# A change to a kernel

A Trainium2 kernel in raw Bass. Each change is traced through the code before it is run; then its result is given, and at the end why.

## The inputs

From the reference program:

~~~python
kernel_name = 'mk_perceiver_d1_seqx_r4_2cc050'
~~~

The reference program's inputs, by name, type and shape:

~~~text
x: float32 [128, 32, 256]
ctx_1024: float32 [128, 257, 256]
L0_xattn_w_sim: float32 [768]
L0_xattn_b_sim: float32 [1]
L0_xattn_W_qv: float32 [1024, 256]
L0_xattn_b_qv: float32 [256]
L0_attn_A: float32 [256, 16, 16]
L0_attn_Bp: float32 [256, 16]
L0_attn_Cp: float32 [256, 16]
L0_attn_Dp: float32 [256]
L0_attn_Wg: float32 [256, 256]
L0_attn_bg: float32 [256]
L0_attn_gamma: float32 [256]
L0_attn_beta: float32 [256]
L0_ffn_fast_b: float32 [16, 16]
L0_ffn_w_fc: float32 [1024, 256]
L0_ffn_w_proj: float32 [256, 1024]
L0_ffn_u: float32 [1024, 16]
L0_ffn_v: float32 [16, 256]
L0_ffn_gate: float32 []
~~~

## The kernel

This version passes the check below. Parts that the changes do not touch are left out, as marked.

~~~python
from contextlib import ExitStack
import numpy as np
import concourse.bass as bass
from concourse import mybir
F32 = mybir.dt.float32
F32R = mybir.dt.float32r
ALU = mybir.AluOpType
ACT = mybir.ActivationFunctionType
AX = mybir.AxisListType
P = 128
EPS = 1e-5
def at_least(eng, sem, count):
    if isinstance(count, int) and count <= 0:
        return
    eng.wait_ge(sem, count)
def known(eng, count):
    return count if isinstance(count, int) else eng.snap(eng.to_reg(count))
def own_waits(eng, ident_made):
    eng.wait_ge(ident_made, 2)
def perceiver_layer(nc, x, ctx, w_sim, b_sim, W_qv, b_qv, A, Bp, Cp, Dp, Wg, bg, gamma, beta,
                    fast_b, w_fc, w_proj, u, v, gate, out):
    BATCH, L, D = x.shape
    J = ctx.shape[1]
    JT = (J - 1) // P
    KD = D // P
    NB = P // L
    GROUPS = BATCH // NB
    N = A.shape[1]
    HID = w_fc.shape[0]
    MT = HID // P
    RANK = u.shape[1]
    CQ = D // NB
    CH = 4
    TOK = CH * P
    CHUNKS = GROUPS // CH
    LAG = L - 1
# ... lines 37 to 39 left out
    gated_dram = nc.dram_tensor("gated_tokens", [BATCH * L, D], F32, kind="Internal").ap()
    scan_dram = nc.dram_tensor("scan_tokens", [BATCH * L, D], F32, kind="Internal").ap()
    SHIFTS = 8
    impulse_dram = nc.dram_tensor("impulse", [D, SHIFTS, 2 * L], F32, kind="Internal").ap()
    def row(vector):
        return vector.rearrange("(a n) -> a n", a=1)
    def everywhere(vector):
        return bass.AP(tensor=vector.tensor, offset=vector.offset, ap=[[0, P]] + [list(d) for d in vector.ap])
    with ExitStack() as whole:
        def sb(name, shape, dt=F32, scope=whole):
            return scope.enter_context(nc.sbuf_tensor(name, shape, dt))
        def ps(name, scope, shape=(P, 512)):
            return scope.enter_context(nc.psum_tensor(name, list(shape), F32))
        def sem(name):
            return whole.enter_context(nc.semaphore(name))
        resid = sb("resid", [P, GROUPS, D])
        scan_x = sb("scan_x", [P, BATCH, CQ])
        toeplitz = sb("toeplitz", [P, CQ, P])
# ... lines 58 to 98 left out
        def magnitudes(dve, scale, w, loaded):
            dve.wait_ge(loaded, 16)
            dve.tensor_reduce(scale, w, AX.X, ALU.add, apply_absolute_value=True).then_inc(sums_done, 1)
        def scales(dve, scale, width, columns, nth):
            dve.wait_ge(sums_done, nth)
            dve.tensor_scalar(scale, scale, 1.0 / width, 1e-5, ALU.mult, ALU.max).then_inc(scales_done, 1)
            dve.wait_ge(scales_done, nth)
            for i, half in enumerate((0.5, -0.5)):
                ins = dve.tensor_scalar(thresholds[:, i, columns], scale, half, None, ALU.mult)
            ins.then_inc(thresholds_done, 1)
        def ternary(dve, i, nth):
            w = fc_in[:, i, :] if i < MT else proj_in[:, i - MT, :]
            b = below[:, 0:D] if i < MT else below[:, :]
            dve.wait_ge(thresholds_done, nth)
            at_least(dve, ternary_done, i)
            dve.tensor_scalar(b, w, thresholds[:, 1, i:i + 1], None, ALU.is_lt).then_inc(below_done, 1)
            dve.wait_ge(below_done, i + 1)
            dve.scalar_tensor_tensor(out=w, in0=w, scalar=thresholds[:, 0, i:i + 1], in1=b,
                                     op0=ALU.is_gt, op1=ALU.subtract).then_inc(ternary_done, 1)
        def scan_load(sp, first_group, groups):
            for q in range(NB):
                rows = gated_dram[bass.ds(first_group * P, groups * P), :]
                src = bass.AP(tensor=rows.tensor, offset=rows.offset + q * CQ,
                              ap=[[D, L], [L * D, groups * NB], [1, CQ]])
                sp.dma_start(scan_x[q * L:(q + 1) * L, bass.ds(first_group * NB, groups * NB), :],
                             src).then_inc(scan_loaded, 16)
        with ExitStack() as one:
# ... lines 126 to 128 left out
            SQUARES = KD * N * N
# ... lines 130 to 148 left out
            bsim_all = sb("bsim_all", [P, 1], scope=s1)
            own_batch = sb("own_batch", [P, NB], scope=s1)
            hc = [sb(f"hc{p}", [P, D], scope=s1) for p in range(2)]
            hc_probT = [sb(f"hc_probT{p}", [P, 2, 2, P], scope=s1) for p in range(2)]
            hcwT = sb("hcwT", [P, KD, P], scope=s1)
            prob = [sb(f"prob{p}", [P, J], scope=s1) for p in range(2)]
            pick = sb("pick", [P, NB], scope=s1)
            hbT = sb("hbT", [P, KD, P], scope=s1)
            hcqT = sb("hcqT", [P, KD, P], scope=s1)
            hc_hi, hc_lo, hcq_hi, hcq_lo = (sb(n, [P, KD, P], F32R, scope=s1) for n in ("hc_hi", "hc_lo", "hcq_hi", "hcq_lo"))
            hb_hi, hb_lo, hq_hi, hq_lo = (sb(n, [P, KD, P], F32R, scope=s1) for n in ("hb_hi", "hb_lo", "hq_hi", "hq_lo"))
            z = sb("z", [P, D], scope=s1)
            zT = sb("zT", [P, KD, P], scope=s1)
            gate_in, dots = (y_in[:, i, :] for i in range(2))
            hq = xn[:, 0, :]
            gated = [sb(f"gated{p}", [P, D], scope=s1) for p in range(2)]
            bn1 = sb("bn1", [P, 6], scope=s1)
            mv1 = sb("mv1", [P, 2], scope=s1)
            ve1 = sb("ve1", [P, 1], scope=s1)
            rstd1 = sb("rstd1", [P, 1], scope=s1)
            bn2 = sb("bn2", [P, 6], scope=s1)
            mv2 = sb("mv2", [P, 2], scope=s1)
            ve2 = sb("ve2", [P, 1], scope=s1)
            rstd2 = sb("rstd2", [P, 1], scope=s1)
            nmr2 = sb("nmr2", [P, 1], scope=s1)
            s1_dot = [sb(f"s1_dot{p}", [P, 1], scope=s1) for p in range(2)]
            neg_max = sb("neg_max", [P, 1], scope=s1)
            row_sum = sb("row_sum", [P, 1], scope=s1)
            row_rec = sb("row_rec", [P, 1], scope=s1)
            best = sb("best", [P, 1], scope=s1)
            bestT = sb("bestT", [P, L], scope=s1)
            neg_top = sb("neg_top", [P, 1], scope=s1)
            top_e = sb("top_e", [P, 1], scope=s1)
            top_eT = sb("top_eT", [P, L], scope=s1)
            top_sum = sb("top_sum", [P, 1], scope=s1)
            top_rec = sb("top_rec", [P, 1], scope=s1)
            c_sb = sb("c_sb", [P, KD, N], scope=s1)
            d_sb = sb("d_sb", [P, KD], scope=s1)
            impulse = sb("impulse_sb", [P, KD, 2 * L], scope=s1)
            turn_ps = [ps(f"turn_ps{i}", s1) for i in range(2)]
            score_ps = ps("score_ps", s1)
            side_ps = ps("side_ps", s1)
            att_ps = ps("att_ps", s1)
            feat_ps = ps("feat_ps", s1)
            qv_ps = ps("qv_ps", s1)
            gate_ps = ps("gate_ps", s1)
            w1_ps = att_ps[:, 256:256 + D]
            gate_th = gate_ps[:, 256:256 + D]
            consts_loaded = sem("consts_loaded")
            w1_loaded = sem("w1_loaded")
            late_loaded = sem("late_loaded")
            states_in = sem("states_in")
            x_loaded = [sem(f"x_loaded{p}") for p in range(2)]
            ctx_loaded = [sem(f"ctx_loaded{p}") for p in range(2)]
            end_loaded = [sem(f"end_loaded{p}") for p in range(2)]
            masks_made = sem("masks_made")
            zeroed = sem("zeroed")
            wg_turned = sem("wg_turned")
            wgT_ready = sem("wgT_ready")
            ends_turned = sem("ends_turned")
            endsT_ready = sem("endsT_ready")
            bn1_done, mv1_done, ve1_done, rstd1_done = (sem(n) for n in ("bn1_done", "mv1_done", "ve1_done", "rstd1_done"))
            bn2_done, mv2_done, ve2_done, rstd2_done = (sem(n) for n in ("bn2_done", "mv2_done", "ve2_done", "rstd2_done"))
            hc_ready = sem("hc_ready")
            dot_done = sem("dot_done")
            w1_placed = sem("w1_placed")
            nmr2_done = sem("nmr2_done")
            bqv_added = sem("bqv_added")
            side_turned = sem("side_turned")
            side_copied = sem("side_copied")
            hcwT_ready = sem("hcwT_ready")
            ctx_turned = sem("ctx_turned")
            ctxT_copied = sem("ctxT_copied")
            end_placed = sem("end_placed")
            scored = sem("scored")
            neg_max_ready = sem("neg_max_ready")
            best_ready = sem("best_ready")
            bestT_ready = sem("bestT_ready")
            neg_top_ready = sem("neg_top_ready")
            exp_done = sem("exp_done")
            row_rec_ready = sem("row_rec_ready")
            prob_ready = sem("prob_ready")
            top_done = sem("top_done")
            top_rec_ready = sem("top_rec_ready")
            pick_ready = sem("pick_ready")
            pooled = sem("pooled")
            attended = sem("attended")
            hq_ready = sem("hq_ready")
            hb_ready = sem("hb_ready")
            hq_turned = sem("hq_turned")
            hcqT_ready = sem("hcqT_ready")
            hc_hi_ready, hc_lo_ready = sem("hc_hi_ready"), sem("hc_lo_ready")
            hb_hi_ready, hb_lo_ready = sem("hb_hi_ready"), sem("hb_lo_ready")
            hq_hi_ready, hq_lo_ready = sem("hq_hi_ready"), sem("hq_lo_ready")
            hcq_hi_ready, hcq_lo_ready = sem("hcq_hi_ready"), sem("hcq_lo_ready")
            wqv_hi_ready, wqv_lo_ready = sem("wqv_hi_ready"), sem("wqv_lo_ready")
            projected = sem("projected")
            x1_ready = sem("x1_ready")
            z_ready = sem("z_ready")
            beta_added = sem("beta_added")
            z_turned = sem("z_turned")
            zT_ready = sem("zT_ready")
            gate_summed = sem("gate_summed")
            gate_in_ready = sem("gate_in_ready")
            tanh_done = sem("tanh_done")
            gated_ready = sem("gated_ready")
            v_next_ready = sem("v_next_ready")
            state_kept = sem("state_kept")
            imp_dot = sem("imp_dot")
            imp_sum = sem("imp_sum")
            imp_first = sem("imp_first")
            impulse_ready = sem("impulse_ready")
            impulse_stored = sem("impulse_stored")
            CONSTS = 2
            LATE = 7
            STATE_LOADS = 3
            STATE_COUNTS = {1: (0,), 2: (1, 2), 3: (3, 4)}
            assert GROUPS - 2 + 1 == L - 1
            FIRST = 4
            def software_pipeline(eng, step):
                for i in range(FIRST):
                    step(i, 0, STATE_COUNTS.get(i, ()))
                with eng.Fori(FIRST // 2, GROUPS // 2 - 1) as pair:
                    for k in range(2):
                        step(pair * 2, k, (pair * 2 + k + 1,))
                for i in range(GROUPS - 2, GROUPS + 2):
                    step(i, 0, ())
            def stages(base, k):
                g = base + k
                if isinstance(g, int):
                    return g, g % 2, g < GROUPS, 1 <= g <= GROUPS, g >= 2
                return g, k, True, True, True
            def min_groups(g):
                return min(g, GROUPS) if isinstance(g, int) else g
            def sixteen(base, k, back):
                if isinstance(base, int):
                    return 16 * ((base + k - back) // 2 + 1)
                return base * 8 + 16 * ((k - back) // 2 + 1)
            block = one.enter_context(nc.Block())
            @block.sync
            def _(sp):
                def load_x(g, p):
                    sp.dma_start(resid[:, bass.ds(g, 1), :].rearrange("p a d -> p (a d)"),
                                 x_tok[bass.ds(g * P, P), :]).then_inc(x_loaded[p], 16)
                def load_ctx(g, p):
                    sp.dma_start(ctxn[p][:, :, :, :],
                                 ctx[bass.ds(g * NB, NB), 0:J - 1, :].rearrange("b (q t) d -> q b t d", t=JT)
                                 ).then_inc(ctx_loaded[p], 16)
                def load_end(g, p):
                    rows = ctx[bass.ds(g * NB, NB), J - 1, :]
                    src = bass.AP(tensor=rows.tensor, offset=rows.offset, ap=[[J * D, NB], [0, L], [1, D]])
                    sp.dma_start(ctx_end[p][:, :], src).then_inc(end_loaded[p], 16)
                load_x(0, 0)
                sp.dma_start(w1_all[:, :], everywhere(w_sim[0:D])).then_inc(w1_loaded, 16)
                sp.dma_start(bsim_all[:, :], everywhere(b_sim)).then_inc(w1_loaded, 16)
                load_ctx(0, 0)
                sp.dma_start(ends[:, :], ctx[:, J - 1, :]).then_inc(consts_loaded, 16)
                sp.dma_start(w23[:, :, :], bass.AP(tensor=w_sim.tensor, offset=D, ap=[[1, P], [D, 2], [P, KD]]),
                             allow_slow_non_contiguous=True).then_inc(consts_loaded, 16)
                load_end(0, 0)
                load_x(1, 1)
                load_ctx(1, 1)
                load_end(1, 1)
                sp.dma_start(wqv_raw, W_qv.rearrange("(k p) n -> p k n", p=P)).then_inc(late_loaded, 16)
                sp.dma_start(wg_in[:, :, :], Wg.rearrange("(k p) n -> p k n", p=P)).then_inc(late_loaded, 16)
                sp.dma_start(bqv_all[:, :], everywhere(b_qv)).then_inc(late_loaded, 16)
                sp.dma_start(bg_all[:, :], everywhere(bg)).then_inc(late_loaded, 16)
                sp.dma_start(beta_all[:, :], everywhere(beta)).then_inc(late_loaded, 16)
                sp.dma_start(gamma_all[:, :], everywhere(gamma)).then_inc(late_loaded, 16)
                sp.dma_start(d_sb[:, :], Dp.rearrange("(k p) -> p k", p=P),
                             allow_slow_non_contiguous=True).then_inc(late_loaded, 16)
                sp.dma_start(a_sb[:, :, :], A.rearrange("(k p) n m -> p k (n m)", p=P)).then_inc(states_in, 16)
                sp.dma_start(states[:, :, 0, :], Bp.rearrange("(k p) n -> p k n", p=P)).then_inc(states_in, 16)
                sp.dma_start(c_sb[:, :, :], Cp.rearrange("(k p) n -> p k n", p=P)).then_inc(states_in, 16)
                def step(base, k, _):
                    g, p, has_a, has_b, has_c = stages(base, k)
                    inside = not isinstance(g, int)
                    if inside or g + 2 < GROUPS:
                        at_least(sp, hc_ready, g + 1)
                        load_x(g + 2, p)
                        at_least(sp, attended, g + 1)
                        load_ctx(g + 2, p)
                        at_least(sp, hq_ready, g + 1)
                        load_end(g + 2, p)
                    if has_c:
                        at_least(sp, gated_ready, g - 1)
                        sp.dma_start(gated_dram[bass.ds((g - 2) * P, P), :], gated[p][:, :]
                                     ).then_inc(gated_stored[p], 16)
                for i in range(2):
                    step(i, 0, ())
                def scan_load_pair(base):
                    sp.wait_ge(gated_stored[0], base * 8 - 16)
                    sp.wait_ge(gated_stored[1], base * 8 - 16)
                    scan_load(sp, base - 4, 2)
                def body(base):
                    step(base, 0, ())
                    if not isinstance(base, int) or base >= 4:
                        scan_load_pair(base)
                    step(base, 1, ())
                body(2)
                with sp.Fori(FIRST // 2, GROUPS // 2 - 1) as pair:
                    body(pair * 2)
                def toeplitz_load(q):
                    for first in range(0, L, SHIFTS):
                        src = bass.AP(tensor=impulse_dram.tensor, offset=q * CQ * SHIFTS * 2 * L + LAG - first,
                                      ap=[[2 * L - 1, SHIFTS], [SHIFTS * 2 * L, CQ], [1, L]])
                        sp.dma_start(toeplitz[q * L + first:q * L + first + SHIFTS, :, q * L:(q + 1) * L], src
                                     ).then_inc(toeplitz_loaded, 16)
                step(GROUPS - 2, 0, ())
                scan_load_pair(GROUPS - 2)
                sp.wait_ge(impulse_ready, 1)
                for c in range(KD):
                    sp.dma_start(impulse_dram[c * P:(c + 1) * P, :, :],
                                 impulse[:, c, :].unsqueeze(1).broadcast_to([P, SHIFTS, 2 * L])).then_inc(impulse_stored, 16)
                sp.dma_start(fc_in[:, :, :], w_fc.rearrange("(m p) d -> p m d", p=P)).then_inc(fc_loaded, 16)
                sp.dma_start(proj_in[:, :, :], w_proj.rearrange("(k p) h -> p k h", p=P)).then_inc(proj_loaded, 16)
                sp.wait_ge(impulse_stored, 16 * KD)
                sp.wait_ge(zeroed, FIRST)
                toeplitz_load(0)
                toeplitz_load(1)
                step(GROUPS - 1, 0, ())
                scan_load_pair(GROUPS)
                toeplitz_load(2)
                toeplitz_load(3)
                step(GROUPS, 0, ())
                sp.wait_ge(scan_loaded, 16 * NB * (GROUPS // 2 - 1))
                sp.wait_ge(gated_stored[0], 16 * (GROUPS // 2))
                scan_load(sp, GROUPS - 2, 1)
                step(GROUPS + 1, 0, ())
            @block.tensor
            def _(pe):
                pe.wait_ge(ident_made, 2)
                def turn_context(g, p, b):
                    at_least(pe, ctxT_copied, g * 4 + b - 1)
                    for c in range(KD):
                        for t in range(JT):
                            mm = pe.transpose(turn_ps[b % 2][:, (c * JT + t) * P:(c * JT + t + 1) * P],
                                              ctxn[p][:, b, t, c * P:(c + 1) * P], ident[:, :])
                    mm.then_inc(ctx_turned, 1)
                def project(parts, row, first=False, last=False):
                    hi, lo = parts
                    for part, w in ((hi, wqv_hi), (hi, wqv_lo), (lo, wqv_hi)):
                        for c in range(KD):
                            mm = pe.matmul(qv_ps[:, 0:D], part[:, c, :], w[:, row * KD + c, :],
                                           start=(first and part is hi and w is wqv_hi and c == 0),
                                           stop=(last and part is lo and c == KD - 1))
                    return mm
                def step(base, k, _):
                    g, p, has_a, has_b, has_c = stages(base, k)
                    o = 1 - p
                    if has_a or has_b:
                        at_least(pe, side_copied, g)
                        if has_a:
                            at_least(pe, hc_ready, g + 1)
                            for c in range(KD):
                                mm = pe.transpose(side_ps[:, c * P:(c + 1) * P], hc[p][:, c * P:(c + 1) * P], ident[:, :])
                        if has_b:
                            at_least(pe, prob_ready, g)
                            for t in range(JT):
                                mm = pe.transpose(side_ps[:, 256 + t * P:256 + (t + 1) * P],
                                                  prob[o][:, t * P:(t + 1) * P], ident[:, :])
                        mm.then_inc(side_turned, 1)
                    if has_a:
                        at_least(pe, ctx_loaded[p], sixteen(base, k, 0))
                        turn_context(g, p, 0)
                        turn_context(g, p, 1)
                        if isinstance(g, int) and g == 0:
                            pe.wait_ge(consts_loaded, 16 * CONSTS)
                            for c in range(KD):
                                mm = pe.transpose(feat_ps[:, c * P:(c + 1) * P], ends[:, c * P:(c + 1) * P], ident[:, :])
                            mm.then_inc(ends_turned, 1)
                    if has_b:
                        if isinstance(g, int) and g == 1:
                            pe.wait_ge(endsT_ready, 1)
                        at_least(pe, pick_ready, g)
                        at_least(pe, hq_hi_ready, g - 1)
                        at_least(pe, hq_lo_ready, g - 1)
                        for c in range(KD):
                            mm = pe.matmul(feat_ps[:, 256 + c * NB:256 + (c + 1) * NB], hc[o][:, c * P:(c + 1) * P],
                                           pick[:, :], start=True, stop=True)
                        mm.then_inc(pooled, 1)
                        at_least(pe, side_copied, g + 1)
                        at_least(pe, hq_ready, g - 1)
                        at_least(pe, dot_done, min_groups(g + 1))
                        for t in range(JT):
                            for b in range(NB):
                                mm = pe.matmul(att_ps[b * L:(b + 1) * L, 0:D], hc_probT[p][:, 1, t, b * L:(b + 1) * L],
                                               ctxn[o][:, b, t, :], start=(t == 0), stop=(t == JT - 1))
                        mm.then_inc(attended, 1)
                    if has_a:
                        turn_context(g, p, 2)
                        turn_context(g, p, 3)
                    if has_c:
                        if isinstance(g, int) and g == 2:
                            pe.wait_ge(wgT_ready, 1)
                        at_least(pe, z_ready, g - 1)
                        for c in range(KD):
                            mm = pe.transpose(gate_ps[:, 256 + c * P:256 + (c + 1) * P], z[:, c * P:(c + 1) * P],
                                              ident[:, :])
                        mm.then_inc(z_turned, 1)
                    if has_b:
                        at_least(pe, hb_ready, g)
                        at_least(pe, hq_ready, g)
                        for c in range(KD):
                            mm = pe.transpose(feat_ps[:, c * P:(c + 1) * P], hq[:, c * P:(c + 1) * P], ident[:, :])
                        mm.then_inc(hq_turned, 1)
                        if isinstance(g, int) and g == 1:
                            pe.wait_ge(late_loaded, 16 * LATE)
                            for e in range(KD):
                                for c in range(KD):
                                    mm = pe.transpose(gate_ps[:, (c * KD + e) * P:(c * KD + e + 1) * P],
                                                      wg_in[:, e, c * P:(c + 1) * P], ident[:, :])
                            mm.then_inc(wg_turned, 1)
                            pe.wait_ge(wqv_lo_ready, 1)
                        at_least(pe, hc_hi_ready, g)
                        at_least(pe, hc_lo_ready, g)
                        at_least(pe, x1_ready, g - 1)
                        project((hc_hi, hc_lo), 0, first=True)
                    if has_a:
                        at_least(pe, ctxT_copied, g * 4 + 4)
                        at_least(pe, end_placed, g + 1)
                        at_least(pe, hcwT_ready, g + 1)
# ... lines 471 to 482 left out
                    if has_b:
# ... lines 484 to 491 left out
                        project((hcq_hi, hcq_lo), 2, last=True).then_inc(projected, 1)
                software_pipeline(pe, step)
            @block.scalar
            def _(act):
                act.wait_ge(w1_loaded, 16 * 2)
                act.copy(w1_ps, w1_all[:, :]).then_inc(w1_placed, 1)
                def step(base, k, _):
                    g, p, has_a, has_b, has_c = stages(base, k)
                    o = 1 - p
                    def turned_context(b):
                        at_least(act, ctx_turned, g * 4 + b + 1)
                        act.copy(ctxT[:, b, :, 0:J - 1], turn_ps[b % 2][:, :].rearrange("p (k j) -> p k j", k=KD)
                                 ).then_inc(ctxT_copied, 1)
# ... lines 505 to 509 left out
                    if has_a or has_b:
# ... lines 511 to 514 left out
                        at_least(act, attended, g - 2)
                        first, last = (0 if has_a else 1), (2 if has_b else 1)
                        act.copy(hc_probT[p][:, first:last, :, :],
                                 side_ps[:, first * 256:last * 256].rearrange("p (f k t) -> p f k t", f=last - first, k=2)
# ... lines 519 to 578 left out
                    if isinstance(g, int) and g == 0:
                        act.wait_ge(late_loaded, 16 * LATE)
                        act.copy(wqv_hi, wqv_raw).then_inc(wqv_hi_ready, 1)
                software_pipeline(act, step)
            @block.gpsimd
            def _(pool):
# ... lines 585 to 587 left out
                pool.wait_ge(ident_made, 1)
                pool.affine_select(out=ident[:, :], in_=ident[:, :], compare_op=ALU.not_equal, fill=1.0, base=0,
                                   pattern=[[-1, P]], channel_multiplier=1).then_inc(ident_made, 1)
                pool.wait_ge(masks_made, 1)
# ... lines 592 to 596 left out
                def inverse_deviation(dst, src, ready, made, count):
                    at_least(pool, ready, count)
                    pool.tensor_tensor(dst, src, neg_half[:, 0:1], ALU.pow).then_inc(made, 1)
                def state_product(count):
                    at_least(pool, state_kept, count)
                    state = states[:, :, bass.ds(count, 1), :].rearrange("p k a n -> p k (a n)")
                    pool.tensor_tensor(v_next[:, :, :, :],
                                       a_sb[:, :, :].rearrange("p k (n m) -> p k m n", n=N),
                                       state.unsqueeze(2).broadcast_to([P, KD, N, N]),
                                       ALU.mult).then_inc(v_next_ready, 1)
                def low_part(lo, full, hi, hi_ready, lo_ready, count):
                    at_least(pool, hi_ready, count)
                    at_least(pool, projected, count - 1)
                    pool.tensor_tensor(lo, full, hi.bitcast(F32), ALU.subtract).then_inc(lo_ready, 1)
                def add_bqv(g):
                    at_least(pool, hc_ready, g + 1)
                    r = resid[:, bass.ds(g, 1), :].rearrange("p a d -> p (a d)")
                    pool.tensor_tensor(r, r, bqv_all[:, :], ALU.add).then_inc(bqv_added, 1)
                def step(base, k, state_steps):
                    g, p, has_a, has_b, has_c = stages(base, k)
                    inside = not isinstance(g, int)
                    o = 1 - p
                    if has_a:
                        if not inside and g == 0:
                            pool.wait_ge(endsT_ready, 1)
                        at_least(pool, scored, g)
                        pool.tensor_copy(ctxT[:, :, :, J - 1],
                                         endsT[:, :, bass.ds(g * NB, NB)].rearrange("p k b -> p b k")
                                         ).then_inc(end_placed, 1)
                    if has_b:
                        low_part(hc_lo[:, :, :], hc_probT[o][:, 0, :, :], hc_hi[:, :, :], hc_hi_ready, hc_lo_ready, g)
                    if has_c:
                        at_least(pool, z_ready, g - 2)
                        inverse_deviation(rstd2[:, :], ve2[:, :], ve2_done, rstd2_done, g - 1)
                    if inside or g + 1 < GROUPS:
                        at_least(pool, hc_ready, g + 1)
                        inverse_deviation(rstd1[:, :], ve1[:, :], ve1_done, rstd1_done, g + 2)
                    if has_c:
                        at_least(pool, z_ready, g - 1)
                        r = resid[:, bass.ds(g - 2, 1), :].rearrange("p a d -> p (a d)")
                        pool.tensor_tensor(r, r, beta_all[:, :], ALU.add).then_inc(beta_added, 1)
                    if not inside and g == 1:
                        pool.wait_ge(states_in, 16 * STATE_LOADS)
                    for s in state_steps[:1]:
                        state_product(s)
                    if not inside and g == GROUPS - 2:
                        pool.wait_ge(state_kept, L - 1)
                        w = states[:, :, 0:L, :]
                        pool.tensor_tensor(w, w, c_sb[:, :, :].unsqueeze(2).broadcast_to([P, KD, L, N]), ALU.mult
                                           ).then_inc(imp_dot, 1)
                    if not inside and g == 0:
                        pool.wait_ge(late_loaded, 16 * LATE)
                        add_bqv(0)
                    if inside or g + 1 < GROUPS:
                        add_bqv(g + 1)
                    if has_b:
                        low_part(hb_lo[:, :, :], hbT[:, :, :], hb_hi[:, :, :], hb_hi_ready, hb_lo_ready, g)
                        low_part(hcq_lo[:, :, :], hcqT[:, :, :], hcq_hi[:, :, :], hcq_hi_ready, hcq_lo_ready, g)
                    for s in state_steps[1:]:
                        state_product(s)
                    if not inside and g < FIRST:
                        part = CQ // FIRST
                        pool.memset(toeplitz[:, g * part:(g + 1) * part, :], 0.0).then_inc(zeroed, 1)
                inverse_deviation(rstd1[:, :], ve1[:, :], ve1_done, rstd1_done, 1)
                pool.memset(impulse[:, :, :], 0.0)
                software_pipeline(pool, step)
            @block.vector
            def _(dve):
# ... lines 665 to 690 left out
                def state_sum(count):
                    at_least(dve, v_next_ready, count + 1)
                    dve.tensor_reduce(states[:, :, bass.ds(count + 1, 1), :].rearrange("p k a n -> p k (a n)"),
                                      v_next[:, :, :, :], AX.X, ALU.add).then_inc(state_kept, 1)
                def impulse_response():
                    dve.wait_ge(imp_dot, 1)
                    dve.wait_ge(zeroed, FIRST)
                    dve.tensor_reduce(impulse[:, :, LAG:LAG + L], states[:, :, 0:L, :], AX.X, ALU.add).then_inc(imp_sum, 1)
                    dve.wait_ge(imp_sum, 1)
                    dve.scalar_tensor_tensor(out=impulse[:, :, LAG], in0=d_sb[:, :], scalar=1.0, in1=impulse[:, :, LAG],
                                             op0=ALU.add, op1=ALU.add).then_inc(imp_first, 1)
                    dve.wait_ge(imp_first, 1)
                    dve.tensor_scalar(impulse[:, :, LAG:LAG + L], impulse[:, :, LAG:LAG + L], 0.5, None, ALU.mult).then_inc(impulse_ready, 1)
                def step(base, k, state_steps):
                    g, p, has_a, has_b, has_c = stages(base, k)
                    inside = not isinstance(g, int)
                    o = 1 - p
# ... lines 708 to 712 left out
                    if has_c:
# ... lines 714 to 728 left out
                        dve.tensor_scalar(ve2[:, :], mv2[:, 1:2], EPS, None, ALU.add).then_inc(ve2_done, 1)
                    if inside or g + 1 < GROUPS:
                        at_least(dve, x_loaded[o], sixteen(base, k, -1))
                        layer_norm1(g + 1, o, g + 1)
                    if has_c:
# ... lines 734 to 736 left out
                    if has_b:
# ... lines 738 to 744 left out
                        at_least(dve, attended, g)
                        at_least(dve, end_loaded[o], sixteen(base, k, 1))
                        at_least(dve, hq_turned, g - 1)
                        dve.scalar_tensor_tensor(out=hq[:, :], in0=ctx_end[o][:, :], scalar=prob[o][:, J - 1:J],
                                                 in1=att_ps[:, 0:D], op0=ALU.mult, op1=ALU.add).then_inc(hq_ready, 1)
                    if inside or g + 1 < GROUPS:
                        normalise1(g + 1, o, g + 1)
                    if has_b:
# ... lines 753 to 797 left out
                    if has_c:
                        at_least(dve, tanh_done, g - 1)
                        at_least(dve, gated_stored[p], sixteen(base, k, 4))
                        dve.scalar_tensor_tensor(out=gated[p][:, :], in0=gate_th, scalar=1.0, in1=z[:, :],
                                                 op0=ALU.add, op1=ALU.mult).then_inc(gated_ready, 1)
                    for s in state_steps[1:]:
                        state_sum(s)
                    if isinstance(g, int) and g == GROUPS - 2:
                        impulse_response()
                    if isinstance(g, int) and g == GROUPS:
                        magnitudes(dve, fc_scale[:, :], fc_in[:, :, :], fc_loaded)
                dve.wait_ge(x_loaded[0], 16)
                layer_norm1(0, 0, 0)
                normalise1(0, 0, 0)
                dve.wait_ge(masks_made, 2)
                software_pipeline(dve, step)
        bn_y_done, mv_y_done, ve_y_done, rstd_y_done = (sem(n) for n in ("bn_y_done", "mv_y_done", "ve_y_done", "rstd_y_done"))
        bn_x_done, mv_x_done, ve_x_done, rstd_x_done = (sem(n) for n in ("bn_x_done", "mv_x_done", "ve_x_done", "rstd_x_done"))
# ... lines 816 to 822 left out
        def half(h):
            return range(h * CH // 2, (h + 1) * CH // 2)
        def res(c, r):
            return resid[:, bass.ds(c * CH + r, 1), :].rearrange("p a d -> p (a d)")
        def y_of(c):
            return (y_in, y_second)[c % 2]
        def y_sums(dve, c, rows):
            if 0 in rows:
                dve.wait_ge(y_loaded[c % 2], 16 * (c // 2 + 1))
            at_least(dve, mv_y_done, c)
            for r in rows:
                ins = dve.bn_stats(bn_y[:, r, :], y_of(c)[:, r, :])
            if CH - 1 in rows:
                ins.then_inc(bn_y_done, 1)
        def y_moments(dve, c):
            dve.wait_ge(bn_y_done, c + 1)
            at_least(dve, centred, min(2 * c, 2))
            at_least(dve, neg_mean_y_done, c - 1)
            for r in range(CH):
                ins = dve.bn_aggr(mv_y[:, r, :], bn_y[:, r, :])
            ins.then_inc(mv_y_done, 1)
            dve.wait_ge(mv_y_done, c + 1)
            at_least(dve, rstd_y_done, c)
            dve.tensor_scalar(ve_y[:, :], mv_y[:, :, 1], EPS, None, ALU.add).then_inc(ve_y_done, 1)
        def centre_first(dve):
            dve.wait_ge(mv_y_done, 1)
            for h in range(2):
                for r in half(h):
                    ins = dve.scalar_tensor_tensor(out=y_in[:, r, :], in0=y_in[:, r, :], scalar=mv_y[:, r, 0:1],
                                                   in1=gamma_all[:, :], op0=ALU.subtract, op1=ALU.mult)
                ins.then_inc(centred, 1)
        def lower_y(pool, c):
            pool.wait_ge(mv_y_done, c + 1)
            at_least(pool, yc_done, 2 * c - 2)
            pool.tensor_tensor(neg_mean_y[:, :], mv_y[:, :, 0], minus_one[:, :], ALU.mult).then_inc(neg_mean_y_done, 1)
        def centre_y(act, c, h):
            act.wait_ge(neg_mean_y_done, c)
            for r in half(h):
                ins = act.activation(y_of(c)[:, r, :], y_of(c)[:, r, :], ACT.Identity, bias=neg_mean_y[:, r:r + 1], scale=1.0)
            ins.then_inc(yc_done, 1)
        def times_gamma(pool, c, h):
            pool.wait_ge(yc_done, 2 * (c - 1) + h + 1)
            part = y_of(c)[:, h * CH // 2:(h + 1) * CH // 2, :]
            pool.tensor_tensor(part, part, gamma_all[:, :].unsqueeze(1).broadcast_to([P, CH // 2, D]), ALU.mult
                               ).then_inc(centred, 1)
        def add_y(dve, c, h):
            dve.wait_ge(centred, 2 * c + h + 1)
            dve.wait_ge(rstd_y_done, c + 1)
            for r in half(h):
                ins = dve.scalar_tensor_tensor(out=res(c, r), in0=y_of(c)[:, r, :], scalar=rstd_y[:, r:r + 1],
                                               in1=res(c, r), op0=ALU.mult, op1=ALU.add)
            ins.then_inc(x2_done, 1)
        def x_sums(dve, c):
            dve.wait_ge(x2_done, 2 * c + 2)
            at_least(dve, mv_x_done, c)
            for r in range(CH):
                ins = dve.bn_stats(bn_x[:, r, :], res(c, r))
            ins.then_inc(bn_x_done, 1)
        def x_moments(dve, c):
            dve.wait_ge(bn_x_done, c + 1)
            at_least(dve, xn_done, min(c, 1))
            at_least(dve, neg_mean_x_done, c - 1)
            for r in range(CH):
                ins = dve.bn_aggr(mv_x[:, r, :], bn_x[:, r, :])
            ins.then_inc(mv_x_done, 1)
            dve.wait_ge(mv_x_done, c + 1)
            at_least(dve, rstd_x_done, c)
            dve.tensor_scalar(ve_x[:, :], mv_x[:, :, 1], EPS, None, ALU.add).then_inc(ve_x_done, 1)
        def norm_first(dve):
            dve.wait_ge(rstd_x_done, 1)
            for r in range(CH):
                ins = dve.tensor_scalar(xn[:, r, :], res(0, r), mv_x[:, r, 0:1], rstd_x[:, r:r + 1],
                                        ALU.subtract, ALU.mult)
            ins.then_inc(xn_done, 1)
        def norm_x(act, c, h):
            act.wait_ge(shift_x_done, c)
            act.wait_ge(x_turned, c)
            for r in half(h):
                ins = act.activation(xn[:, r, :], res(c, r), ACT.Identity, bias=shift_x[:, r:r + 1],
                                     scale=rstd_x[:, r:r + 1])
            if h == 1:
                ins.then_inc(xn_done, 1)
        def deviation_y(pool, c):
            pool.wait_ge(ve_y_done, c + 1)
            at_least(pool, x2_done, 2 * c)
            pool.tensor_tensor(rstd_y[:, :], ve_y[:, :], neg_half[:, 0:CH], ALU.pow).then_inc(rstd_y_done, 1)
        def deviation_x(pool, c):
            pool.wait_ge(ve_x_done, c + 1)
            at_least(pool, xn_done, c)
            pool.tensor_tensor(rstd_x[:, :], ve_x[:, :], neg_half[:, 0:CH], ALU.pow).then_inc(rstd_x_done, 1)
        def lower_x(pool, c):
            pool.wait_ge(mv_x_done, c + 1)
            pool.tensor_tensor(neg_mean_x[:, :], mv_x[:, :, 0], minus_one[:, :], ALU.mult).then_inc(neg_mean_x_done, 1)
            pool.wait_ge(neg_mean_x_done, c)
            pool.wait_ge(rstd_x_done, c + 1)
            pool.tensor_tensor(shift_x[:, :], neg_mean_x[:, :], rstd_x[:, :], ALU.mult).then_inc(shift_x_done, 1)
        with ExitStack() as two:
# ... lines 920 to 930 left out
            EARLY = 2 * CH * NB
            y_turned = sb("y_turned", [P, CQ // NB, P], scope=two)
            y_early = sb("y_early", [P, EARLY, CQ], scope=two)
            LATE = BATCH - EARLY
# ... lines 935 to 956 left out
            BANK = 4
            W_LOADS = 4
            SCANS = CQ // BANK
            TURNS = 2 * MT * KD // BANK + MT // BANK + 1
            block = two.enter_context(nc.Block())
            @block.sync
            def _(sp):
                sp.wait_ge(gated_stored[1], 16 * (GROUPS // 2))
                scan_load(sp, GROUPS - 1, 1)
                sp.dma_start(u_in[:, :, :], u.rearrange("(m p) r -> p m r", p=P)).then_inc(w_loaded, 16)
                sp.dma_start(v_in[:, :], v).then_inc(w_loaded, 16)
# ... lines 968 to 970 left out
                def store_scan(source, first, batches, done):
                    for q in range(NB):
                        dst = bass.AP(tensor=scan_dram.tensor, offset=first * L * D + q * CQ,
                                      ap=[[D, L], [L * D, batches], [1, CQ]])
                        sp.dma_start(dst, source[q * L:(q + 1) * L, first:first + batches, :]).then_inc(done, 16)
# ... lines 976 to 987 left out
            def _(pool):
                pool.memset(minus_lo[0:P // 2, :], 0.0)
                pool.memset(minus_lo[P // 2:P, :], -1.0).then_inc(minus_lo_made, 1)
                pool.wait_ge(minus_lo_made, 1)
                pool.memset(minus_one[:, :], -1.0).then_inc(minus_one_made, 1)
                pool.memset(ones[:, :], 1.0).then_inc(ones_made, 1)
                deviation_y(pool, 0)
                deviation_x(pool, 0)
            @block.tensor
            def _(pe):
# ... lines 998 to 1004 left out
                for bank in range(SCANS // 4):
# ... lines 1006 to 1010 left out
                    mm.then_inc(early_turned, 1)
                pe.wait_ge(scan_loaded, 16 * NB * (GROUPS // 2 + 1))
                for j in range(CQ):
                    bank = j // BANK
# ... lines 1015 to 1099 left out
            def _(dve):
# ... lines 1101 to 1120 left out
                for q in range(4):
                    for part in range(2):
                        if q % 2 == 0:
                            ins = dve.tensor_copy(u_parts[:, :, q, part, :], u_hi[:, :, :].bitcast(F32))
                        else:
                            ins = dve.tensor_tensor(u_parts[:, :, q, part, :], u_scaled[:, :, :],
                                                    u_hi[:, :, :].bitcast(F32), ALU.subtract)
# ... lines 1128 to 1152 left out
        with ExitStack() as three:
# ... lines 1154 to 1157 left out
            SQ = 4
# ... lines 1159 to 1183 left out
            BEHIND = 3
            def has(c, ahead=0):
                return 0 <= c + ahead < CHUNKS
            def tile(c, m):
                return c * MT + m
# ... lines 1189 to 1191 left out
                def load_y(c):
                    at_least(sp, x2_done, 2 * (c - 1))
                    sp.dma_start(y_of(c)[:, :, :], scan_dram[c * TOK:(c + 1) * TOK, :].rearrange("(r p) d -> p r d", p=P)
                                 ).then_inc(y_loaded[c % 2], 16)
# ... lines 1196 to 1206 left out
                def turn_in(c):
                    at_least(pe, xn_done, c + 1)
                    at_least(pe, xn_lo_done, c)
                    at_least(pe, lr_done, c)
                    for k in range(KD):
                        for r in range(CH):
                            mm = pe.transpose(xt_ps[k][:, r * P:(r + 1) * P], xn[:, r, k * P:(k + 1) * P], ident[:, :])
                    mm.then_inc(x_turned, 1)
                def low_rank(c):
                    at_least(pe, xn_hi_done, c + 1)
                    at_least(pe, xn_lo_done, c + 1)
                    for k in range(KD):
                        for i, part in enumerate((xn_hi, xn_lo)):
                            mm = pe.matmul(lr_ps[:, :], low_in[:, k, :], part[:, c, k, :], start=(k == 0 and i == 0),
                                           stop=(k == KD - 1 and i == 1))
                    mm.then_inc(lr_summed, 1)
                def hidden(c, m):
                    at_least(pe, sq_done, tile(c, m) - 1)
                    for k in range(KD):
                        for i, part in enumerate((xn_hi, xn_lo)):
                            pe.matmul(fc_ps[m % 2][:, :], fc_T[:, k, m * P:(m + 1) * P], part[:, c, k, :],
                                      start=(k == 0 and i == 0), stop=False)
                    if m == 0:
                        at_least(pe, lr_done, c + 1)
                    pe.matmul(fc_ps[m % 2][:, :], low_out[:, m * P:(m + 1) * P], lr_parts[:, c % 2, :], start=False, stop=True
                              ).then_inc(fc_summed, 1)
# ... lines 1233 to 1261 left out
                def split_hi(c):
                    at_least(act, x_turned, c + 1)
                    for k in range(KD):
                        ins = act.copy(xn_hi[:, c, k, :], xt_ps[k][:, :])
                    ins.then_inc(xn_hi_done, 1)
                def low_rank_hi(c):
                    at_least(act, lr_summed, c + 1)
                    at_least(act, lr_done, c)
                    act.copy(lr_hi[:, :], lr_ps[:, :]).then_inc(lr_hi_done, 1)
                def relu_tile(c, m):
                    at_least(act, fc_summed, tile(c, m) + 1)
                    at_least(act, sq_done, tile(c, m) - 1)
                    act.activation(relu[m % 2], fc_ps[m % 2][:, :], ACT.Relu, scale=fc_square[:, m:m + 1]
                                   ).then_inc(relu_done, 1)
                def square_hi(c, m):
                    at_least(act, sq_done, tile(c, m) + 1)
                    at_least(act, proj_tile, tile(c, m) + 1 - MT)
                    at_least(act, sq_lo_done, tile(c, m) + 1 - MT)
                    act.copy(sq_hi[:, m, :], sq[m % SQ]).then_inc(sq_hi_done, 1)
# ... lines 1281 to 1303 left out
                def square_lo(c, m):
                    at_least(pool, sq_hi_done, tile(c, m) + 1)
                    at_least(pool, proj_tile, tile(c, m) + 1 - MT)
                    pool.tensor_tensor(sq_lo[:, m, :], sq[m % SQ], sq_hi[:, m, :].bitcast(F32), ALU.subtract
                                       ).then_inc(sq_lo_done, 1)
# ... lines 1309 to 1326 left out
                def split_lo(c):
                    at_least(dve, xn_hi_done, c + 1)
                    for k in range(KD):
                        ins = dve.tensor_tensor(xn_lo[:, c, k, :], xt_ps[k][:, :], xn_hi[:, c, k, :].bitcast(F32),
                                                ALU.subtract)
                    ins.then_inc(xn_lo_done, 1)
                def low_rank_parts(c):
                    at_least(dve, lr_hi_done, c + 1)
                    at_least(dve, fc_summed, (c - 1) * MT)
                    dve.scalar_tensor_tensor(out=lr_parts[:, c % 2, :], in0=lr_hi[:, :].bitcast(F32), scalar=minus_lo[:, 0:1],
                                             in1=lr_ps[:, :], op0=ALU.mult, op1=ALU.add).then_inc(lr_done, 1)
                def square(c, m):
                    at_least(dve, relu_done, tile(c, m) + 1)
                    at_least(dve, sq_hi_done, tile(c, m) + 1 - SQ)
                    at_least(dve, sq_lo_done, tile(c, m) + 1 - SQ)
                    dve.scalar_tensor_tensor(out=sq[m % SQ], in0=fc_ps[m % 2][:, :], scalar=0.0, in1=relu[m % 2],
                                             op0=ALU.max, op1=ALU.mult).then_inc(sq_done, 1)
                def result(c, h):
                    bank = proj_ps[c % 2][h][:, :].rearrange("p (r d) -> p r d", r=2)
                    part = resid[:, c * CH + 2 * h:c * CH + 2 * h + 2, :]
                    at_least(dve, proj_tile, (c + 1) * MT)
                    dve.tensor_tensor(bank, bank, proj_scale_all[:, :].unsqueeze(1).broadcast_to([P, 2, D]), ALU.mult
                                      ).then_inc(out_scaled, 1)
                    at_least(dve, out_scaled, 2 * c + h + 1)
                    dve.tensor_tensor(part, bank, part, ALU.add).then_inc(out_ready, 1)
# ... lines 1352 to 1375 left out
_INS = ['x', 'ctx_1024', 'L0_xattn_w_sim', 'L0_xattn_b_sim', 'L0_xattn_W_qv', 'L0_xattn_b_qv', 'L0_attn_A',
        'L0_attn_Bp', 'L0_attn_Cp', 'L0_attn_Dp', 'L0_attn_Wg', 'L0_attn_bg', 'L0_attn_gamma', 'L0_attn_beta',
        'L0_ffn_fast_b', 'L0_ffn_w_fc', 'L0_ffn_w_proj', 'L0_ffn_u', 'L0_ffn_v', 'L0_ffn_gate']
def kernel(**inputs):
    import concourse.bacc as _bacc
    from concourse.bass_utils import run_bass_kernel_spmd as _run
    nc = _bacc.Bacc("TRN2", target_bir_lowering=False, num_devices=1)
    arrays, args = {}, []
    for name in _INS:
# ... lines 1385 to 1388 left out
        args.append(nc.dram_tensor(f"in_{name}", a.shape, mybir.dt.from_np(a.dtype), kind="ExternalInput").ap())
    shape = inputs['x'].shape
    args.append(nc.dram_tensor("out_0", shape, F32, kind="ExternalOutput").ap())
# ... lines 1392 to 1395 left out
~~~

## The check

Each version is built for the chip and then run in the instruction-level simulator with its race detector on. The run must end, and the outputs must be finite and agree with the reference within bounds. A version can fail by a data race, a semaphore race, a deadlock, NaN or inf, wrong values, a read of memory that it has not written, or a refusal by the build. The simulator fills memory that was never written with NaN and refuses most reads of bytes that still belong to an earlier tile.

## Change 1, to the kernel above

~~~diff
--- before.py
+++ after.py
@@ -266,13 +266,8 @@
             assert GROUPS - 2 + 1 == L - 1
             FIRST = 4
             def software_pipeline(eng, step):
-                for i in range(FIRST):
-                    step(i, 0, STATE_COUNTS.get(i, ()))
-                with eng.Fori(FIRST // 2, GROUPS // 2 - 1) as pair:
-                    for k in range(2):
-                        step(pair * 2, k, (pair * 2 + k + 1,))
-                for i in range(GROUPS - 2, GROUPS + 2):
-                    step(i, 0, ())
+                for i in range(GROUPS + 2):
+                    step(i, 0, STATE_COUNTS.get(i, (i + 1,) if FIRST <= i < GROUPS - 2 else ()))
             def stages(base, k):
                 g = base + k
                 if isinstance(g, int):
@@ -344,10 +339,10 @@
                     step(base, 0, ())
                     if not isinstance(base, int) or base >= 4:
                         scan_load_pair(base)
-                    step(base, 1, ())
+                    step(base + 1, 0, ())
                 body(2)
-                with sp.Fori(FIRST // 2, GROUPS // 2 - 1) as pair:
-                    body(pair * 2)
+                for base in range(FIRST, GROUPS - 2, 2):
+                    body(base)
                 def toeplitz_load(q):
                     for first in range(0, L, SHIFTS):
                         src = bass.AP(tensor=impulse_dram.tensor, offset=q * CQ * SHIFTS * 2 * L + LAG - first,
~~~

### Trace

1. Hunks in order.
 - Hunk 1: `software_pipeline` loses `eng.Fori(FIRST // 2, GROUPS // 2 - 1)` and becomes one Python loop `for i in range(GROUPS + 2)`. The third argument is `STATE_COUNTS.get(i, (i + 1,) if FIRST <= i < GROUPS - 2 else ())`. This reaches pe, act, pool and dve, with every semaphore and p-indexed buffer of block one.
 - Hunk 2a: in sp's `body`, `step(base, 1, ())` becomes `step(base + 1, 0, ())`. It touches `x_loaded`, `ctx_loaded`, `end_loaded`, `gated_stored`.
 - Hunk 2b: sp's `Fori` becomes `for base in range(FIRST, GROUPS - 2, 2): body(base)`. It touches `scan_load_pair` and `scan_loaded`.

2. Sizes. `turn_context` runs b = 0..3, and `hc_probT` is cut at `b * L:(b + 1) * L` for b in NB, so NB = 4 and L = 32. `assert GROUPS - 2 + 1 == L - 1` gives GROUPS = L = 32. The old loop took pair = 2..14, so base = 4, 6, ..., 28 and g = 4..29, with k = 0 then 1. Around it stood steps 0..3 and 30..33. The new loop takes i = 0..33. Same steps, same order, each once.

3. State counts. Is any count dropped or doubled? Old: step 1 has (0,), step 2 has (1, 2), step 3 has (3, 4), the loop has `pair * 2 + k + 1`, that is 5 at g = 4, 6 at g = 5, 30 at g = 29; steps 30..33 have none. New: i = 0 falls to the default, 4 <= 0 is false, (). i = 1, 2, 3 come from the dictionary. i = 4 gives (5,), i = 17 gives (18,), i = 29 gives (30,), i = 30 gives (). The counts 0..30 make 31 increments of `state_kept` through `state_sum`, and `pool.wait_ge(state_kept, L - 1)` at g = 30 asks for 31. The sum meets the constant.

4. `stages` with an integer g in 4..29. `return g, g % 2, g < GROUPS, 1 <= g <= GROUPS, g >= 2`. At g = 4: p = 0, True, True, True. At g = 17: p = 1, all True. At g = 29: p = 1, all True. The symbolic branch returned k and three Trues, with base even, so k = g % 2. Equal in each field, and `o = 1 - p` follows.

5. `sixteen`: does the integer form give other wait values? At g = 4, back = 4: 16 * (0 // 2 + 1) = 16. The symbolic form: 4 * 8 + 16 * ((0 - 4) // 2 + 1) = 32 - 16 = 16. At g = 17, back = 1: 16 * (16 // 2 + 1) = 144; symbolic with base 16, k = 1: 128 + 16 = 144. At g = 29, back = -1: 16 * (30 // 2 + 1) = 256; symbolic: 28 * 8 + 16 * (2 // 2 + 1) = 224 + 32 = 256. The base is even, so pulling base / 2 out of the floor division is exact.

6. `at_least` drops a wait when an integer count is at most zero; the symbolic form always waited. Does any wait vanish for g >= 4? The smallest printed counts at g = 4: `attended, g - 2` is 2, `z_ready, g - 2` is 2, `projected, count - 1` with count g is 3, `gated_stored[p]` is 16, `hq_hi_ready, g - 1` is 3. `ctxT_copied, g * 4 + b - 1` is at least 15. None reaches zero, so no printed wait goes.

7. Flags hanging on `inside` or on `isinstance(g, int)`. These now become "not inside" for g = 4..29, so each printed branch needs checking.
 - `if inside or g + 2 < GROUPS` (sp): at g = 29, 31 < 32, taken. `inside or g + 1 < GROUPS` (pool and dve, all copies): 30 < 32, taken.
 - `not inside and g == 0`, `g == 1`, `g == GROUPS - 2`: no value of 4..29 equals those.
 - `not inside and g < FIRST` (the `toeplitz` memset): g = 4 is excluded, so `zeroed` still stops at 4, as `dve.wait_ge(zeroed, FIRST)` and sp's wait ask.
 - pe's `isinstance(g, int) and g == 0/1/2`, act's `g == 0`, dve's `g == GROUPS - 2` and `g == GROUPS`: none newly met.
 - `min_groups(g + 1)`: min(30, 32) = 30 at g = 29, equal to the symbolic g + 1.
 Parts of step (pe, act, dve), layer_norm1, normalise1 are left out; a branch there cannot be judged. `project` is printed on pe and has no such test.

8. sp's `body`. `body(2)`: `step(2, 0)`, the test `base >= 4` is false, so no scan load; then `step(3, 0)`, where g = 3, p = 1, as `step(2, 1)` gave. For base = 4 the test `not isinstance(base, int) or base >= 4` is false on its left and true on its right, so `scan_load_pair(4)` runs: it waits 4 * 8 - 16 = 16 on each of `gated_stored[0]` and `[1]`, then loads groups 0 and 1. Step 2 stored group 0 on p = 0 and step 3 stored group 1 on p = 1, so 16 covers both. Base = 16: waits 112, seven stores per parity, and loads groups 12 and 13; the seventh even store is group 12 and the seventh odd one 13. Base = 28: waits 208, loads groups 24 and 25.
 The tail: `scan_load_pair(30)` loads 26 and 27, `scan_load_pair(32)` loads 28 and 29. Pair loads are bases 4..28 (13) plus 30 and 32, so 15 pairs of NB DMAs, which matches `16 * NB * (GROUPS // 2 - 1)`. One suspicion is that a wait such as 16 can be filled by a later store while an earlier one is partial: the Trainium skill's DMA page warns of exactly that when two DMAs in flight share a semaphore. At base 4 sp has issued step 4, which stores group 2 on `gated_stored[0]`, before waiting 16. Group 2's store needs `gated_ready` 3, and dve writes gated[0] at g = 4 only after `at_least(dve, gated_stored[p], sixteen(base, k, 4))` = 16, that is after group 0's store is complete. So only one store per parity is in flight, and the wait means what it says.

9. Operand legality of the constant forms. `bass.ds(g, 1)` with integers, `load_x(0, 0)`, `load_ctx(1, 1)`, `load_end(1, 1)`, `scan_load_pair(GROUPS - 2)` and `step(GROUPS - 1, 0, ())` already build with constants. The new constants lie between those: resid index at most g + 2 = 31, ctx rows up to 31 * 4 + 3 = 127, states index count + 1 at most 31. In range.

10. Did the loop's back edge order anything? Each engine had its own `Fori`; steps 0 to 3 and 30 to 33, as well as k = 0 to k = 1 inside, had no edge. The edge fell only from an odd to an even step. Across 5 → 6 the printed reuse is guarded by counts: `hq` by `hq_turned, g - 1`, `gated[p]` by `gated_stored`, `v_next` by `state_kept`, `ctxT` by `scored, g`, `side_ps` by `side_copied, g`, `low_part` destinations by `projected, count - 1`. These compare with 4 → 5, which never had an edge, and parity only swaps buffers. sp's loads into `ctxn[p]` wait `attended, g + 1`, independent of the loop. No printed access leaned on the branch.

11. Names and space: no buffer, bank or semaphore is added. The instruction count grows by about thirteen copies of each two-step body; nothing in SBUF or PSUM grows. The Trainium skill does not say that a longer straight stream is illegal. `base` in sp's new loop shadows nothing that a later line reads; `toeplitz_load` uses its own names.

12. Weighing. The change turns register arithmetic into the same constants. No semaphore value, parity, address or order differs in the printed code. The riskiest access is the unrolled `scan_load_pair(base)` reading `gated_dram`, closed by `sp.wait_ge(gated_stored[0], base * 8 - 16)` with its twin and by dve's `sixteen(base, k, 4)`. What remains open is a left-out branch on the integer type of g, which is not assumed. The forecast is that the version passes.

Verdict before the run: it passes the check (chance of passing: 94 in 100).

### Result

The version passed the check. It also gave the right result on a Trainium2 chip.

## Why change 1 passed

A near version deadlocked:

~~~text
DeadlockException: Deadlock detected!
simulate(): machine quiescent with 12 timeline(s) still parked — deadlock:
  Core 0: PL waits for DVE, DVE waits for PL.
  Core 0: PL is stuck at I-5353 (TensorTensor, kernel.py:598): state_kept (Sem190) is 0 and must be >= 1. DVE I-6116 (TensorReduce, kernel.py:688) would add 1, but DVE is stuck at it; 31 more instructions would add to it.
  Core 0: DVE is stuck at I-6116 (TensorReduce, kernel.py:688): v_next_ready (Sem189) is 0 and must be >= 2. PL I-5353 (TensorTensor, kernel.py:598) would add 1, but PL is stuck at it; 31 more instructions would add to it.
[cut]
~~~

From that version to this one:

~~~diff
--- before.py
+++ after.py
@@ -268,5 +268,5 @@
             def software_pipeline(eng, step):
                 for i in range(GROUPS + 2):
-                    step(i, 0, STATE_COUNTS.get(i, (i + 1,) if i < GROUPS - 2 else ()))
+                    step(i, 0, STATE_COUNTS.get(i, (i + 1,) if FIRST <= i < GROUPS - 2 else ()))
             def stages(base, k):
                 g = base + k
~~~

The unrolled loop hands out state counts by a dictionary lookup with a default, so the easiest break is at a step that `STATE_COUNTS` does not list. The code settles it: the guard `(i + 1,) if FIRST <= i < GROUPS - 2 else ()` gives step 0 an empty tuple. Step 1 then takes count 0 from the dictionary, steps 2 and 3 take 1 to 4, and steps 4 to 29 take 5 to 30. These are the 31 counts of the old pipeline in the same order.

The near version tested only `i < GROUPS - 2`, so step 0 received `(1,)`. On Pool, `state_product(1)` runs `at_least(pool, state_kept, count)` and waits for 1. On the Vector engine, `state_sum(1)` waits for `v_next_ready` at `count + 1`, which is 2. Count 0, which needs no earlier state, comes only in step 1, behind both on their own engines.

The message names exactly this pair: I-5353 waits for `state_kept`, and I-6116 waits for `v_next_ready`. Its "31 more instructions" fits 32 counts in that version, one of them the stuck one. The deciding rule comes from the code and the message: two waits on two engines, each with all its increments behind the other, never end.

The trace in hindsight. Step 3 decided it: it evaluates i = 0 and closes on "4 <= 0 is false, ()", the very term the near version lacked. It did not spell out the deadlock that the term prevents.

Step 11 has one wrong count: it says the stream "grows by about thirteen copies of each two-step body". Thirteen copies replace one loop body, so the growth is twelve.

Step 7 left branches in unprinted lines on the integer type of g open; the simulator pass and the correct chip result settle that for this kernel. Step 10 argued from printed waits only that the loop edge carried no needed order, and the clean race-detector run agrees. Step 12 named the scan load as the riskiest access, while the near run broke at the state counts.

To carry over. When a hardware loop and its special first steps are merged into one Python loop with a default, evaluate the default at every index missing from the dictionary, the first index above all, and check that a two-engine recurrence still starts with count 0.
